# A change to a kernel

A Trainium2 kernel in Tile for eight cores. Each change is traced through the code before it is run; then its result is given, and at the end why.

## The inputs

From the reference program:

~~~python
kernel_name = 'mk_xattn_ffn_d1_seqx_r4_3042fd'
~~~

The reference program's inputs, by name, type and shape, before any split over the cores:

~~~text
x: bfloat16 [4, 512, 512]
ctx_2048: bfloat16 [4, 512, 512]
L0_ffn_Wr: bfloat16 [512, 8]
L0_ffn_Wg: bfloat16 [8, 512, 512]
L0_ffn_Wu: bfloat16 [8, 512, 512]
L0_ffn_Wd: bfloat16 [8, 512, 512]
~~~

## The kernel

This version passes the check below.

~~~python
from concourse import mybir, bass
from concourse.libnrt import (
    TRN2_NUM_CORES_PER_NODE,
    PhysicalAddress,
    get_dma_mask_from_physical,
    logical_to_physical_core_id,
)
from concourse.masks import make_identity
F = mybir.dt.float32
B = mybir.dt.bfloat16
U32 = mybir.dt.uint32
I32 = mybir.dt.int32
A = mybir.AluOpType
AF = mybir.ActivationFunctionType
X = mybir.AxisListType.X
C1 = 52
KC = 24576.0
def core_rank(phys, node):
    return [logical_to_physical_core_id(c, node, trn_type="TRN2") for c in range(TRN2_NUM_CORES_PER_NODE)].index(phys)
def route(phys, node, rank):
    me = core_rank(phys, node)
    dst = logical_to_physical_core_id(me - me % 8 + rank, node, trn_type="TRN2")
    return PhysicalAddress.from_phys(dst), get_dma_mask_from_physical(phys, dst)
def arms_needed():
    n = TRN2_NUM_CORES_PER_NODE
    maps = [[logical_to_physical_core_id(c, node, trn_type="TRN2") for c in range(n)] for node in range(4)]
    if all(m == maps[0] for m in maps):
        return n
    return 2 * n if maps[0] == maps[2] and maps[1] == maps[3] else 4 * n
def input_shard_spec():
    return {
        "x": (("core_a", "core_b"), "hbm", None),
        "ctx_2048": (("core_a", "core_b"), "hbm", None),
    }
def kernel(tc, ins, outs):
    nc = tc.nc
    out = outs[0]
    groups = [list(range(8))]
    with tc.sbuf_pool(name="sb", bufs=1) as sb, tc.psum_pool(name="ps", bufs=2) as pp:
        every = sb.tile([128, 2, 8, 2, 256], B, name="every")
        cx = [sb.tile([128, 2, n], B, name="cx%d" % n) for n in (512, 528)]
        ident = sb.tile([128, 128], B, name="ident")
        make_identity(nc, ident[:])
        nc.vector.memset(every[:, 0, 1:8].rearrange("p b c d -> p (b c d)").bitcast(F), 0.0)
        nc.gpsimd.memset(every[:, 1, 1:8].rearrange("p b c d -> p (b c d)").bitcast(F), 0.0)
        with tc.collective(replica_groups=groups, shared_outs=[every[:], cx[0][:], cx[1][:]], sems=10) as cc:
            with tc.manual_schedule():
                program(tc, ins, out, sb, pp, cc, every, cx, ident)
def program(tc, ins, out, sb, pp, cc, every, cx, ident):
        nc = tc.nc
        V, S, G, T = nc.vector, nc.scalar, nc.gpsimd, nc.tensor
        POOL = mybir.EngineType.Pool
        def psum(tag, shape, dt=F):
            return pp.tile(shape, dt, name="p" + tag, tag=tag)
        def warm(n, tag="mm"):
            p = psum(tag, [128, 512])
            for i in range(n):
                T.matmul(p[:], zf[:, 0:128], zf[:], start=True, stop=True)
        xb = sb.tile([128, 2, 512], B, name="xb")
        cb = sb.tile([128, 2, 512], B, name="cb")
        wr = sb.tile([128, 4, 9], B, name="wr")
        wg = sb.tile([128, 8, 4, 512], B, name="wg")
        wu = sb.tile([128, 8, 4, 512], B, name="wu")
        wd = sb.tile([128, 8, 4, 512], B, name="wd")
        for n in range(2):
            nc.sync.dma_start(out=cb[:, n], in_=ins["ctx_2048"][0, n * 128:n * 128 + 128])
        nc.sync.dma_start(out=xb[:], in_=ins["x"][0].rearrange("(a p) d -> p a d", p=128))
        nc.sync.dma_start(out=wr[:, :, 0:8], in_=ins["L0_ffn_Wr"][:].rearrange("(k p) e -> p k e", p=128))
        def load_gu(e):
            a = nc.sync.dma_start(out=wg[:, e], in_=ins["L0_ffn_Wg"][e].rearrange("(k p) f -> p k f", p=128))
            nc.sync.dma_start(out=wu[:, e], in_=ins["L0_ffn_Wu"][e].rearrange("(k p) f -> p k f", p=128))
            return a
        load_gu(0)
        load_gu(1)
        S.preload_act_table(AF.Sqrt)
        eps = sb.tile([128, 1], F, name="eps")
        V.memset(eps[:], 1e-5)
        zf = sb.tile([128, 512], B, name="zf")
        V.memset(zf[:], 0.0)
        sc9 = sb.tile([128, 2, 9], F, name="sc9")
        V.memset(sc9[:], 1.0)
        ones = sb.tile([128, 128], B, name="ones")
        G.memset(ones[:], 1.0)
        G.memset(wr[:, :, 8:9], -1.0 / 512)
        um = sb.tile([128, 128], B, name="um")
        G.affine_select(um[:], ones[:], [[1, 128]], A.is_gt, 0.0, base=0, channel_multiplier=-1)
        G.affine_select(um[:], um[:], [[1, 128]], A.not_equal, -128.0, base=0, channel_multiplier=-1)
        iop = sb.tile([128, 64], F, name="iop")
        G.iota(iop[:], [[1, 64]], base=-128, channel_multiplier=0, allow_small_or_imprecise_dtypes=True)
        G.memset(iop[:, C1:64], 4096.0)
        io8 = sb.tile([128, 8], U32, name="io8")
        G.iota(io8[:], [[1, 8]], base=0, channel_multiplier=0)
        sid = sb.tile([128, 1], F, name="sid")
        for h in range(2):
            G.iota(sid[64 * h:64 * h + 64], [[0, 1]], base=-128, channel_multiplier=1, allow_small_or_imprecise_dtypes=True)
            G.affine_select(sid[64 * h:64 * h + 64], sid[64 * h:64 * h + 64], [[0, 1]], A.is_ge, 4096.0,
                            base=C1 - 1, channel_multiplier=-1)
        hT = sb.tile([128, 8, 4, 2, 64], B, name="hT")
        warm(3)
        cam = sb.tile([128, 8], B, name="cam")
        st = sb.tile([128, 2, 6], F, name="st")
        mv = sb.tile([128, 2, 2], F, name="mv")
        nm1 = sb.tile([128, 2], F, name="nm1")
        sd1 = sb.tile([128, 2], F, name="sd1")
        rs1 = sb.tile([128, 2], F, name="rs1")
        xc = sb.tile([128, 2, 512], F, name="xc")
        cmx = sb.tile([8, 1], F, name="cmx")
        cdg = sb.tile([8, 8], B, name="cdg")
        csafe = sb.tile([128, 8], F, name="csafe")
        cs1 = sb.tile([128, 8], F, name="cs1")
        own = sb.tile([128, 1040], B, name="own")
        cdq0 = own[:, 1024:1040].bitcast(F)
        csum = sb.tile([128, 8], F, name="csum")
        xT = sb.tile([128, 4, 2, 128], B, name="xT")
        cmT = psum("g", [8, 128], B)
        cbp = psum("g", [128, 8])
        csp = psum("u", [128, 8])
        pxT = psum("u", [128, 4, 2, 128], B)
        for n in range(2):
            V.tensor_reduce(cam[:, 4 * n:4 * n + 4], cb[:, n].rearrange("p (k c) -> p k c", k=4), X, A.max,
                            apply_absolute_value=True)
        T.transpose(cmT[:], cam[:], ident[:])
        for k in range(4):
            for i in range(2):
                T.transpose(pxT[:, k, i], xb[:, i, k * 128:k * 128 + 128], ident[:])
        S.copy(xT[:], pxT[:])
        V.bn_stats(st[:, 0], xb[:, 0])
        V.tensor_reduce(cmx[:], cmT[:], X, A.max)
        V.bn_aggr(mv[:, 0], st[:, 0])
        V.tensor_scalar(cdg[:], ident[0:8, 0:8], cmx[:], None, A.mult)
        T.matmul(cbp[:], ones[0:8, :], cdg[:], start=True, stop=True)
        V.tensor_scalar(nm1[:, 0:1], mv[:, 0, 0:1], -1.0, None, A.mult)
        G.tensor_scalar(xc[:, 0], xb[:, 0], nm1[:, 0:1], 1.0, A.add, A.mult)
        V.bn_stats(st[:, 1], xb[:, 1])
        V.tensor_scalar(csafe[:], cbp[:], 1e-6, None, A.max)
        V.bn_aggr(mv[:, 1], st[:, 1])
        V.reciprocal(cs1[:], csafe[:])
        V.tensor_scalar(nm1[:, 1:2], mv[:, 1, 0:1], -1.0, None, A.mult)
        G.tensor_scalar(xc[:, 1], xb[:, 1], nm1[:, 1:2], 1.0, A.add, A.mult)
        V.tensor_scalar(cs1[:], cs1[:], 448.0, None, A.mult)
        V.tensor_scalar(cdq0, csafe[:], 1.0 / 448.0, None, A.mult)
        S.activation(sd1[:], mv[:, :, 1], AF.Sqrt, bias=eps[:], scale=1.0)
        V.reciprocal(rs1[:], sd1[:])
        for k in range(4):
            T.matmul(csp[:], ones[:], wr[:, k, 0:8], start=(k == 0), stop=(k == 3))
        warm(12)
        cq = sb.tile([128, 2, 2, 2, 128], F, name="cq")
        ct = sb.tile([128, 2, 512], B, name="ct")
        cd = sb.tile([128, 2, 512], B, name="cd")
        xq = sb.tile([128, 2, 4, 128], F, name="xq")
        xt = sb.tile([128, 2, 512], B, name="xt")
        xd = sb.tile([128, 2, 512], B, name="xd")
        xr = sb.tile([128, 2, 4, 128], B, name="xr")
        xv = sb.tile([128, 2, 4, 128], B, name="xv")
        xam = sb.tile([128, 2, 4], F, name="xam")
        xsafe = sb.tile([128, 2, 4], F, name="xsafe")
        xs1 = sb.tile([128, 2, 4], F, name="xs1")
        co = [own[:, 512 * h:512 * h + 512] for h in range(2)]
        cqf = [cq[:, h].rearrange("p a b c -> p (a b c)") for h in range(2)]
        xqf = [xq[:, h].rearrange("p b c -> p (b c)") for h in range(2)]
        xrf = [xr[:, h].rearrange("p b c -> p (b c)") for h in range(2)]
        rsb = rs1[:].unsqueeze(2).broadcast_to([128, 2, 4])
        def scale_act(o, i, s):
            S.activation(o, i, AF.Copy, scale=s)
        def scale_pool(o, i, s):
            G.tensor_scalar(o, i, s, 1.0, A.mult, A.mult)
        def times17(t, q):
            G.tensor_scalar(t, q, 17.0, 1.0, A.mult, A.mult)
        def absmax(i):
            V.tensor_reduce(xam[:, i], xc[:, i].rearrange("p (k c) -> p k c", k=4), X, A.max, apply_absolute_value=True)
        def rest(d, q, t):
            V.tensor_tensor(d, q, t, A.subtract)
        def join(r, t, d):
            V.tensor_tensor(r, t, d, A.add)
        def floor_ulp(r):
            return V.tensor_scalar(r, r, KC, KC, A.add, A.subtract)
        def cquant(h):
            for n in range(2):
                for kk in range(2):
                    k = 2 * h + kk
                    scale_act(cq[:, h, n, kk], cb[:, n, k * 128:k * 128 + 128], cs1[:, n * 4 + k:n * 4 + k + 1])
        cquant(1)
        times17(ct[:, 1], cqf[1])
        cquant(0)
        times17(ct[:, 0], cqf[0])
        G.tensor_tensor(cd[:, 0], cqf[0], ct[:, 0], A.subtract)
        absmax(0)
        absmax(1)
        V.tensor_tensor(xsafe[:], xam[:], rsb, A.mult)
        V.tensor_copy(csum[:], csp[:])
        V.tensor_scalar(xsafe[:], xsafe[:], 1e-4, None, A.max)
        V.reciprocal(xs1[:], xsafe[:])
        V.scalar_tensor_tensor(xs1[:], xs1[:], 448.0, rsb, A.mult, A.mult)
        for i in range(2):
            for k in range(4):
                scale_act(xq[:, i, k], xc[:, i, k * 128:k * 128 + 128], xs1[:, i, k:k + 1])
            if i == 1:
                S.activation(xt[:, 1], xqf[1], AF.Copy, scale=17.0)
        rest(cd[:, 1], cqf[1], ct[:, 1])
        join(co[1], ct[:, 1], cd[:, 1])
        V.tensor_scalar(sc9[:, :, 0:8].rearrange("p a (k h) -> p a k h", h=2),
                        xsafe[:].unsqueeze(3).broadcast_to([128, 2, 4, 2]), 1.0 / 448.0, None, A.mult)
        floor_ulp(co[1])
        V.tensor_scalar(xt[:, 0], xqf[0], 17.0, None, A.mult)
        join(co[0], ct[:, 0], cd[:, 0])
        last_round = floor_ulp(co[0])
        parts = ((1, slice(512, 1040)), (0, slice(0, 512)))
        for arm in tc.SwitchCoreId([POOL], n=arms_needed()):
            phys = int(arm) % TRN2_NUM_CORES_PER_NODE
            rank = arm.logical % 8
            for n, part in parts:
                for to in (rank ^ 1, rank):
                    pa, mask = route(phys, arm.node_id_4, to)
                    cc.remote_dma(cx[n][:, rank % 2], own[:, part], remote_sem=cc.sems[8 + n], pid=pa.pnc,
                                  routing_id=pa.rid, dma_engine_mask=mask)
        for n, part in parts:
            cc.wait_inc(cc.sems[8 + n], 32, acquire=[cx[n][:]])
        gate = load_gu(2)
        tc.add_manual_dep(gate.ins, last_round.ins.name,
                          mybir.DependencyInfo(mybir.DependencyClass.Sync, mybir.DependencyReason.DATA),
                          reason="the swap goes first")
        for e in range(3, 8):
            load_gu(e)
        for j in range(2):
            for e in range(8):
                nc.sync.dma_start(
                    out=wd[:, e, :, j * 256:(j + 1) * 256],
                    in_=ins["L0_ffn_Wd"][e, :, j * 256:(j + 1) * 256].rearrange("(k p) f -> p k f", p=128))
        cdqk = sb.tile([128, 4, 4], F, name="cdqk")
        mw = sb.tile([128, 4, 4, 9], F, name="mw")
        ms = sb.tile([128, 4, 9], F, name="ms")
        mhl = sb.tile([128, 4, 2, 9], B, name="mhl")
        wqT = sb.tile([128, 4, 4, 128], B, name="wqT")
        xrT = sb.tile([128, 4, 2, 128], B, name="xrT")
        xvT = sb.tile([128, 4, 2, 128], B, name="xvT")
        mp = psum("g", [128, 4, 4, 9])
        KS = (2, 3, 0, 1)
        def cblk(k, n):
            at = (n % 2) * 256 + (k % 2) * 128
            return cx[k // 2][:, n // 2, at:at + 128]
        cps = {}
        def cturn(k, tag):
            cps[k] = psum(tag, [128, 4, 128], B)
            for n in range(4):
                T.transpose(cps[k][:, n], cblk(k, n), ident[:])
        def cevac(k, eng, ns=range(4)):
            if eng is V:
                V.tensor_tensor(wqT[:, k], cps[k][:], cdqk[:, k].unsqueeze(2).broadcast_to([128, 4, 128]), A.mult)
            else:
                for n in ns:
                    scale_act(wqT[:, k, n], cps[k][:, n], cdqk[:, k, n:n + 1])
        def turn(dst, src, i, tag, eng):
            p = psum(tag, [128, 4, 128], B)
            for k in range(4):
                T.transpose(p[:, k], src[:, i, k], ident[:])
            if eng is V:
                V.tensor_copy(dst[:, :, i], p[:])
            else:
                S.copy(dst[:, :, i], p[:])
        def project(k):
            for n in range(4):
                T.matmul(mp[:, k, n], cblk(k, n), wr[:, n], start=True, stop=True)
        aps = [psum("mm", [128, 512]) for i in range(2)]
        def attn(i, ks):
            for k in ks:
                T.matmul(aps[i][:], xvT[:, k, i], wqT[:, k].rearrange("p a b -> p (a b)"), start=False,
                         stop=(k == KS[3]))
        warm(3, "u")
        project(2)
        project(3)
        cturn(2, "tp")
        cturn(3, "tp")
        warm(1, "u")
        project(0)
        project(1)
        for a in range(2):
            V.tensor_copy(cdqk[:, :, 2 * a:2 * a + 2],
                          cx[1][:, a, 512:528].bitcast(F).rearrange("p (n k) -> p k n", k=4))
        rest(xd[:, 0], xqf[0], xt[:, 0])
        join(xrf[0], xt[:, 0], xd[:, 0])
        rest(xd[:, 1], xqf[1], xt[:, 1])
        floor_ulp(xrf[0])
        join(xrf[1], xt[:, 1], xd[:, 1])
        V.tensor_tensor(mw[:], mp[:], cdqk[:].unsqueeze(3).broadcast_to([128, 4, 4, 9]), A.mult)
        floor_ulp(xrf[1])
        V.tensor_reduce(ms[:], mw[:].rearrange("p k n e -> p k e n"), X, A.add)
        for i in range(2):
            for k in range(4 - i):
                scale_pool(xv[:, i, k], xr[:, i, k], sc9[:, i, 2 * k:2 * k + 1])
        cevac(2, S)
        cevac(3, S)
        for i in range(2):
            T.matmul(aps[i][:], ident[:], xb[:, i], start=True, stop=False)
        rp = psum("g", [128, 2, 9, 9])
        for i in range(2):
            for k in range(4):
                T.matmul(rp[:, i, 8], xT[:, k, i], wr[:, k], start=(k == 0), stop=(k == 3))
        turn(xrT, xr, 0, "u", S)
        scale_act(xv[:, 1, 3], xr[:, 1, 3], sc9[:, 1, 6:7])
        V.tensor_copy(mhl[:, :, 0], ms[:])
        cturn(0, "tp")
        V.tensor_tensor(mhl[:, :, 1], ms[:], mhl[:, :, 0], A.subtract)
        turn(xrT, xr, 1, "u", V)
        cturn(1, "tp")
        cevac(0, S, (0, 1))
        turn(xvT, xv, 0, "u", S)
        cevac(0, S, (2, 3))
        for i in range(2):
            for k in range(4):
                T.matmul(rp[:, i, 2 * k:2 * k + 2], xrT[:, k, i], mhl[:, k], start=True, stop=True)
        cevac(1, V)
        attn(0, KS[:1])
        turn(xvT, xv, 1, "u", S)
        attn(0, KS[1:])
        attn(1, KS[:2])
        zs = sb.tile([128, 2, 9, 9], F, name="zs")
        V.tensor_tensor(zs[:], rp[:], sc9[:].unsqueeze(3).broadcast_to([128, 2, 9, 9]), A.mult)
        raw = sb.tile([128, 2, 9], F, name="raw")
        V.tensor_reduce(raw[:], zs[:].rearrange("p a g e -> p a e g"), X, A.add)
        z = sb.tile([128, 2, 8], F, name="z")
        top = sb.tile([128, 2, 8], F, name="top")
        idx = sb.tile([128, 2, 8], U32, name="idx")
        for i in range(2):
            V.scalar_tensor_tensor(z[:, i], csum[:], raw[:, i, 8:9], raw[:, i, 0:8], A.mult, A.add)
        for i in range(2):
            V.max(top[:, i], z[:, i])
        for i in range(2):
            V.max_index(idx[:, i], top[:, i], z[:, i])
        m12 = sb.tile([128, 2, 2, 8], F, name="m12")
        V.tensor_tensor(m12[:], io8[:].unsqueeze(1).unsqueeze(1).broadcast_to([128, 2, 2, 8]),
                        idx[:, :, 0:2].rearrange("p i j -> p j i").unsqueeze(3).broadcast_to([128, 2, 2, 8]), A.is_equal)
        mk = sb.tile([128, 2, 8], B, name="mk")
        V.tensor_tensor(mk[:], m12[:, 0], m12[:, 1], A.add)
        wsl = sb.tile([128, 8], F, name="wsl")
        G.memset(wsl[:], 0.0)
        G.memset(hT[:, :, :, :, C1:64], 0.0)
        most = sb.tile([128, 1], I32, name="most")
        pos = psum("g", [128, 2, 8])
        load = psum("u", [128, 2, 8])
        T.matmul(pos[:], um[:], mk[:], start=True, stop=True)
        T.matmul(load[:], ones[:], mk[:], start=True, stop=True)
        attn(1, KS[2:])
        warm(9, "tp")
        x2 = sb.tile([128, 2, 512], F, name="x2")
        x2n = sb.tile([128, 2, 512], B, name="x2n")
        st2 = sb.tile([128, 2, 6], F, name="st2")
        mv2 = sb.tile([128, 2, 2], F, name="mv2")
        sd2 = sb.tile([128, 2], F, name="sd2")
        rs2 = sb.tile([128, 2], F, name="rs2")
        nm2 = sb.tile([128, 2], F, name="nm2")
        poss = sb.tile([128, 2, 8], F, name="poss")
        def place(pr, at):
            V.tensor_tensor(pm[:, :, 2 * pr:2 * pr + 2], iop[:, 0:C1].unsqueeze(1).unsqueeze(1).broadcast_to([128, 2, 2, C1]),
                            at[:, :, 2 * pr:2 * pr + 2].unsqueeze(3).broadcast_to([128, 2, 2, C1]), A.is_equal)
        pm = sb.tile([128, 2, 8, C1], B, name="pm")
        pt = sb.tile([128, 2, 4, 128], B, name="pt")
        V.bn_stats(st2[:, 0], aps[0][:])
        V.bn_aggr(mv2[:, 0], st2[:, 0])
        place(0, pos)
        V.bn_stats(st2[:, 1], aps[1][:])
        S.copy(x2[:, 0], aps[0][:])
        V.bn_aggr(mv2[:, 1], st2[:, 1])
        S.activation(sd2[:], mv2[:, :, 1], AF.Sqrt, bias=eps[:], scale=1.0)
        S.copy(x2[:, 1], aps[1][:])
        S.preload_act_table(AF.Silu)
        V.tensor_reduce(most[:], load[:].rearrange("p a e -> p (a e)"), X, A.max)
        V.reciprocal(rs2[:], sd2[:])
        V.scalar_tensor_tensor(nm2[:], mv2[:, :, 0], -1.0, rs2[:], A.mult, A.mult)
        def norm(eng, i, c):
            eng.tensor_scalar(x2n[:, i, c], x2[:, i, c], rs2[:, i:i + 1], nm2[:, i:i + 1], A.mult, A.add)
        norm(G, 0, slice(0, 384))
        norm(V, 0, slice(384, 512))
        norm(V, 1, slice(0, 512))
        V.tensor_copy(poss[:], pos[:])
        mrs = []
        for i in range(2):
            mr = sb.tile([128, 4, 2, 64], B, name="mr%d" % i)
            mk3 = mk[:, i].rearrange("p (a b) -> p a b", b=2)
            for h in range(2):
                G.tensor_copy(mr[:, :, h], mk3[:, :, h if i == 0 else 1 - h].unsqueeze(2).broadcast_to([128, 4, 64]))
            mrs.append(mr)
        xg = sb.tile([128, 4, 4, 4, C1], B, name="xg")
        def gather(pr):
            for h in range(2):
                gp = [psum(("tp", "mm")[i], [128, 2, 2, C1]) for i in range(2)]
                for i in range(2):
                    for k in (2 * h, 2 * h + 1):
                        T.matmul(gp[i][:, k % 2], x2n[:, i, k * 128:k * 128 + 128], pm[:, i, 2 * pr:2 * pr + 2],
                                 start=True, stop=True)
                S.copy(xg[:, 2 * h:2 * h + 2, pr, 0:4:3], gp[0][:])
                V.tensor_copy(xg[:, 2 * h:2 * h + 2, pr, 1:3], gp[1][:])
        gap = sb.tile([128, 2], F, name="gap")
        th = sb.tile([128, 2], F, name="th")
        w12 = sb.tile([128, 2, 2], F, name="w12")
        wm = sb.tile([128, 2, 2, 8], F, name="wm")
        wts = sb.tile([128, 2, 8], B, name="wts")
        def route_weights():
            V.tensor_tensor(gap[:], top[:, :, 0], top[:, :, 1], A.subtract)
            V.scalar_tensor_tensor(gap[:], gap[:], 0.5, rs2[:], A.mult, A.mult)
            S.activation(th[:], gap[:], AF.Tanh)
            V.tensor_scalar(w12[:, 0], th[:], 0.5, 0.5, A.mult, A.add)
            V.tensor_scalar(w12[:, 1], th[:], -0.5, 0.5, A.mult, A.add)
            V.tensor_tensor(wm[:], m12[:], w12[:].unsqueeze(3).broadcast_to([128, 2, 2, 8]), A.mult)
            V.tensor_tensor(wts[:], wm[:, 0], wm[:, 1], A.add)
        def slot_weights():
            wsp = psum("mm", [128, 8])
            for e in range(8):
                for h in range(2):
                    i = h if e % 2 == 0 else 1 - h
                    T.matmul(wsp[64 * h:64 * h + C1, e:e + 1], pm[:, i, e], wts[:, i, e:e + 1], start=True, stop=True)
            for h in range(2):
                V.tensor_copy(wsl[64 * h:64 * h + C1], wsp[64 * h:64 * h + C1])
        def return_map(i):
            ptp = psum("mm", [128, 4, 128])
            for q in range(4):
                T.matmul(ptp[:, q], mrs[i][:, q].rearrange("p a b -> p (a b)"), um[:], start=True, stop=True)
            V.tensor_scalar(pt[:, i], ptp[:], sid[:], None, A.is_equal)
        yp = sb.tile([128, 2, 4, 2, 256], B, name="yp")
        def gate_up(e):
            pr, par = e // 2, e % 2
            pg = psum("g", [128, 4, 2 * C1])
            pu = psum("u", [128, 4, 2 * C1])
            for w, p in ((wg, pg), (wu, pu)):
                for f in range(4):
                    for k in range(4):
                        T.matmul(p[:, f], w[:, e, k, f * 128:f * 128 + 128],
                                 xg[:, k, pr, 2 * par:2 * par + 2].rearrange("p a b -> p (a b)"),
                                 start=(k == 0), stop=(k == 3))
            sg = sb.tile([128, 4, 2 * C1], B, name="sg", bufs=2)
            S.activation(sg[:], pg[:], AF.Silu)
            V.tensor_tensor(hT[:, e, :, :, 0:C1], pu[:].rearrange("p f (a b) -> p f a b", a=2),
                            sg[:].rearrange("p f (a b) -> p f a b", a=2), A.mult)
        def down(j, e):
            pr, par = e // 2, e % 2
            if j and e == 7:
                for c, eng in ((0, V), (1, S)):
                    py = psum(("g", "u")[c], [128, 128])
                    for f in range(4):
                        T.matmul(py[:], hT[:, e, f].rearrange("p a b -> p (a b)"),
                                 wd[:, e, f, 256 + c * 128:256 + c * 128 + 128], start=(f == 0), stop=(f == 3))
                    for p, at in ((slice(0, 64), par), (slice(64, 128), 1 - par)):
                        o = yp[p, j, pr, at, c * 128:c * 128 + 128]
                        if c:
                            S.activation(o, py[p], AF.Copy, scale=wsl[p, e:e + 1])
                        else:
                            V.tensor_scalar(o, py[p], wsl[p, e:e + 1], None, A.mult)
                return
            py = psum(("g", "u", "tp")[e % 3], [128, 256])
            for f in range(4):
                T.matmul(py[:], hT[:, e, f].rearrange("p a b -> p (a b)"), wd[:, e, f, j * 256:j * 256 + 256],
                         start=(f == 0), stop=(f == 3))
            for p, at in ((slice(0, 64), par), (slice(64, 128), 1 - par)):
                if e % 2:
                    V.tensor_scalar(yp[p, j, pr, at], py[p], wsl[p, e:e + 1], None, A.mult)
                else:
                    S.activation(yp[p, j, pr, at], py[p], AF.Copy, scale=wsl[p, e:e + 1])
        def combine(j):
            po = [psum("mm", [128, 256]) for i in range(2)]
            for qs in ((0, 1, 2), (3,)):
                for i in range(2):
                    for q in qs:
                        T.matmul(po[i][:], pt[:, i, q], yp[:, j, q, i], start=(q == 0), stop=(q == 3))
            for i in range(2):
                V.tensor_tensor(every[:, j, 0, i], po[i][:], x2[:, i, j * 256:j * 256 + 256], A.add)
        REST = 128 - C1
        def spill():
            iox = sb.tile([128, REST], F, name="iox")
            G.iota(iox[:], [[1, REST]], base=C1 - 128, channel_multiplier=0, allow_small_or_imprecise_dtypes=True)
            sp = sb.tile([128, 16], F, name="spos")
            px = sb.tile([128, REST], B, name="px")
            pxt = sb.tile([128, 128], B, name="pxt")
            xe = sb.tile([128, 4, REST], B, name="xe")
            he = sb.tile([128, 4, REST], B, name="he")
            se = sb.tile([128, 4, REST], B, name="se")
            ye = sb.tile([128, 512], B, name="ye")
            we = sb.tile([128, 1], F, name="we")
            def one(i, e):
                V.tensor_scalar(px[:], iox[:], sp[:, bass.ds(i * 8 + e, 1)], None, A.is_equal)
                tg = psum("tp", [128, 4, REST])
                for k in range(4):
                    T.matmul(tg[:, k], x2n[:, bass.ds(i, 1), k * 128:k * 128 + 128].rearrange("p a c -> p (a c)"),
                             px[:], start=True, stop=True)
                V.tensor_copy(xe[:], tg[:])
                tp = psum("mm", [128, 128], B)
                T.transpose(tp[0:REST], px[:], ident[:])
                V.tensor_copy(pxt[0:REST], tp[0:REST])
                tw = psum("mm", [128, 1])
                T.matmul(tw[0:REST], px[:], wts[:, bass.ds(i, 1), bass.ds(e, 1)].rearrange("p a e -> p (a e)"),
                         start=True, stop=True)
                V.tensor_copy(we[0:REST], tw[0:REST])
                pg = psum("g", [128, 4, REST])
                pu = psum("u", [128, 4, REST])
                for w, p in ((wg, pg), (wu, pu)):
                    for f in range(4):
                        for k in range(4):
                            T.matmul(p[:, f], w[:, bass.ds(e, 1), k, f * 128:f * 128 + 128].rearrange(
                                "p a c -> p (a c)"), xe[:, k], start=(k == 0), stop=(k == 3))
                S.activation(se[:], pg[:], AF.Silu)
                V.tensor_tensor(he[:], pu[:], se[:], A.mult)
                ty = psum("tp", [128, 512])
                for f in range(4):
                    T.matmul(ty[0:REST], he[:, f], wd[:, bass.ds(e, 1), f].rearrange("p a c -> p (a c)"),
                             start=(f == 0), stop=(f == 3))
                S.activation(ye[0:REST], ty[0:REST], AF.Copy, scale=we[0:REST])
                to = psum("mm", [128, 512])
                T.matmul(to[:], pxt[0:REST], ye[0:REST], start=True, stop=True)
                mine = x2[:, bass.ds(i, 1)].rearrange("p a c -> p (a c)")
                V.tensor_tensor(mine, to[:], mine, A.add)
            at = psum("g", [128, 16])
            T.matmul(at[:], um[:], mk[:].rearrange("p a e -> p (a e)"), start=True, stop=True)
            V.tensor_copy(sp[:], at[:])
            cnt = sb.tile([128, 16], I32, name="cnt")
            V.tensor_copy(cnt[:], load[:].rearrange("p a e -> p (a e)"))
            route_weights()
            with tc.For_i(0, 2, 1) as i:
                with tc.For_i(0, 8, 1) as e:
                    count = nc.values_load(cnt[0:1, bass.ds(i * 8 + e, 1)], min_val=0, max_val=128)
                    with tc.If(count > C1):
                        one(i, e)
        gather(0)
        deepest = nc.values_load(most[0:1, 0:1], min_val=0, max_val=128)
        with tc.If(deepest > C1):
            spill()
        for pr in range(1, 4):
            place(pr, poss)
        for e in range(8):
            gate_up(e)
            if e in (0, 2, 4):
                gather(e // 2 + 1)
            elif e == 1:
                route_weights()
            elif e == 5:
                slot_weights()
            elif e > 5:
                return_map(e - 6)
        of = out[:].flatten_outer_dims().rearrange("(r a p) d -> p r a d", r=8, p=128)
        pieces = [[(slice(64 * h, 64 * h + 64), a) for a in range(2) for h in range(2)] for j in range(2)]
        def collect(j):
            for arm in tc.SwitchCoreId([POOL], n=arms_needed()):
                phys = int(arm) % TRN2_NUM_CORES_PER_NODE
                rank = arm.logical % 8
                if rank:
                    pa, mask = route(phys, arm.node_id_4, 0)
                    for n, (h, a) in enumerate(pieces[j]):
                        cc.remote_dma(every[h, j, rank, a], every[h, j, 0, a], remote_sem=cc.sems[4 * j + n], pid=pa.pnc,
                                      routing_id=pa.rid, dma_engine_mask=mask)
                else:
                    cc.wait_entry_barrier(synchronizes=[every[:, j]])
                    n = 0
                    for r in range(1, 8):
                        src = logical_to_physical_core_id(arm.logical + r, arm.node_id_4, trn_type="TRN2")
                        n += bin(get_dma_mask_from_physical(src, phys)).count("1")
                    for m, (h, a) in enumerate(pieces[j]):
                        cc.wait_inc(cc.sems[4 * j + m], n, acquire=[every[h, j, 1:8, a]])
            cols = slice(j * 256, j * 256 + 256)
            nc.sync.dma_start(out=of[:, 0, :, cols], in_=every[:, j, 0])
            for h, a in pieces[j]:
                nc.sync.dma_start(out=of[h, 1:8, a, cols], in_=every[h, j, 1:8, a])
        for e in range(8):
            down(0, e)
        down(1, 0)
        combine(0)
        collect(0)
        for e in range(1, 8):
            down(1, e)
        combine(1)
        collect(1)
~~~

## The check

Each version is built for the chip and then run in the instruction-level simulator with its race detector on. The run must end, and the outputs must be finite and agree with the reference within bounds. A version can fail by a data race, a semaphore race, a deadlock, NaN or inf, wrong values, a read of memory that it has not written, or a refusal by the build. The simulator fills memory that was never written with NaN and refuses most reads of bytes that still belong to an earlier tile. Tile gives a tile its slot at its first write; tiles of one tag take their slots in the order in which the code first writes them, while other ready work may be reordered; a deadlock over slots is found when the kernel is built.

## Change 1, to the kernel above

~~~diff
--- before.py
+++ after.py
@@ -114,23 +114,24 @@
         xT = sb.tile([128, 4, 2, 128], B, name="xT")
         cmT = psum("g", [8, 128], B)
         cbp = psum("g", [128, 8])
-        csp = psum("u", [128, 8])
-        pxT = psum("u", [128, 4, 2, 128], B)
+        csp = psum("tp", [128, 8])
+        pxT = [psum("u", [128, 2, 2, 128], B) for h in range(2)]
         for n in range(2):
             V.tensor_reduce(cam[:, 4 * n:4 * n + 4], cb[:, n].rearrange("p (k c) -> p k c", k=4), X, A.max,
                             apply_absolute_value=True)
         T.transpose(cmT[:], cam[:], ident[:])
         for k in range(4):
             for i in range(2):
-                T.transpose(pxT[:, k, i], xb[:, i, k * 128:k * 128 + 128], ident[:])
-        S.copy(xT[:], pxT[:])
+                T.transpose(pxT[k // 2][:, k % 2, i], xb[:, i, k * 128:k * 128 + 128], ident[:])
+        S.copy(xT[:, 0:2], pxT[0][:])
         V.bn_stats(st[:, 0], xb[:, 0])
         V.tensor_reduce(cmx[:], cmT[:], X, A.max)
         V.bn_aggr(mv[:, 0], st[:, 0])
         V.tensor_scalar(cdg[:], ident[0:8, 0:8], cmx[:], None, A.mult)
+        V.tensor_scalar(nm1[:, 0:1], mv[:, 0, 0:1], -1.0, None, A.mult)
+        S.activation(xc[:, 0], xb[:, 0], AF.Identity, bias=nm1[:, 0:1], scale=1.0)
+        S.copy(xT[:, 2:4], pxT[1][:])
         T.matmul(cbp[:], ones[0:8, :], cdg[:], start=True, stop=True)
-        V.tensor_scalar(nm1[:, 0:1], mv[:, 0, 0:1], -1.0, None, A.mult)
-        G.tensor_scalar(xc[:, 0], xb[:, 0], nm1[:, 0:1], 1.0, A.add, A.mult)
         V.bn_stats(st[:, 1], xb[:, 1])
         V.tensor_scalar(csafe[:], cbp[:], 1e-6, None, A.max)
         V.bn_aggr(mv[:, 1], st[:, 1])
@@ -334,13 +335,25 @@
         wsl = sb.tile([128, 8], F, name="wsl")
         G.memset(wsl[:], 0.0)
         G.memset(hT[:, :, :, :, C1:64], 0.0)
+        mrs = []
+        for i in range(2):
+            mr = sb.tile([128, 4, 2, 64], B, name="mr%d" % i)
+            mk3 = mk[:, i].rearrange("p (a b) -> p a b", b=2)
+            for h in range(2):
+                G.tensor_copy(mr[:, :, h], mk3[:, :, h if i == 0 else 1 - h].unsqueeze(2).broadcast_to([128, 4, 64]))
+            mrs.append(mr)
         most = sb.tile([128, 1], I32, name="most")
         pos = psum("g", [128, 2, 8])
         load = psum("u", [128, 2, 8])
         T.matmul(pos[:], um[:], mk[:], start=True, stop=True)
         T.matmul(load[:], ones[:], mk[:], start=True, stop=True)
         attn(1, KS[2:])
-        warm(9, "tp")
+        warm(4, "tp")
+        ptp = [psum("gu"[i], [128, 4, 128]) for i in range(2)]
+        for i in range(2):
+            for q in range(4):
+                T.matmul(ptp[i][:, q], mrs[i][:, q].rearrange("p a b -> p (a b)"), um[:], start=True, stop=True)
+        warm(3, "tp")
         x2 = sb.tile([128, 2, 512], F, name="x2")
         x2n = sb.tile([128, 2, 512], B, name="x2n")
         st2 = sb.tile([128, 2, 6], F, name="st2")
@@ -372,13 +385,6 @@
         norm(V, 0, slice(384, 512))
         norm(V, 1, slice(0, 512))
         V.tensor_copy(poss[:], pos[:])
-        mrs = []
-        for i in range(2):
-            mr = sb.tile([128, 4, 2, 64], B, name="mr%d" % i)
-            mk3 = mk[:, i].rearrange("p (a b) -> p a b", b=2)
-            for h in range(2):
-                G.tensor_copy(mr[:, :, h], mk3[:, :, h if i == 0 else 1 - h].unsqueeze(2).broadcast_to([128, 4, 64]))
-            mrs.append(mr)
         xg = sb.tile([128, 4, 4, 4, C1], B, name="xg")
         def gather(pr):
             for h in range(2):
@@ -411,10 +417,7 @@
             for h in range(2):
                 V.tensor_copy(wsl[64 * h:64 * h + C1], wsp[64 * h:64 * h + C1])
         def return_map(i):
-            ptp = psum("mm", [128, 4, 128])
-            for q in range(4):
-                T.matmul(ptp[:, q], mrs[i][:, q].rearrange("p a b -> p (a b)"), um[:], start=True, stop=True)
-            V.tensor_scalar(pt[:, i], ptp[:], sid[:], None, A.is_equal)
+            V.tensor_scalar(pt[:, i], ptp[i][:], sid[:], None, A.is_equal)
         yp = sb.tile([128, 2, 4, 2, 256], B, name="yp")
         def gate_up(e):
             pr, par = e // 2, e % 2
@@ -506,7 +509,7 @@
                 T.matmul(to[:], pxt[0:REST], ye[0:REST], start=True, stop=True)
                 mine = x2[:, bass.ds(i, 1)].rearrange("p a c -> p (a c)")
                 V.tensor_tensor(mine, to[:], mine, A.add)
-            at = psum("g", [128, 16])
+            at = psum("tp", [128, 16])
             T.matmul(at[:], um[:], mk[:].rearrange("p a e -> p (a e)"), start=True, stop=True)
             V.tensor_copy(sp[:], at[:])
             cnt = sb.tile([128, 16], I32, name="cnt")
@@ -523,6 +526,8 @@
             spill()
         for pr in range(1, 4):
             place(pr, poss)
+        for i in range(2):
+            return_map(i)
         for e in range(8):
             gate_up(e)
             if e in (0, 2, 4):
@@ -531,8 +536,6 @@
                 route_weights()
             elif e == 5:
                 slot_weights()
-            elif e > 5:
-                return_map(e - 6)
         of = out[:].flatten_outer_dims().rearrange("(r a p) d -> p r a d", r=8, p=128)
         pieces = [[(slice(64 * h, 64 * h + 64), a) for a in range(2) for h in range(2)] for j in range(2)]
         def collect(j):
~~~

### Trace

**Step 1. Hunks in order.**
- Prologue: `csp` moves from tag `u` to `tp`. `pxT` becomes two `u` tiles [128,2,2,128] bf16. The copy to `xT` is split, `nm1[:, 0:1]` moves up, and centring of `xc[:, 0]` goes from Pool `tensor_scalar` to ScalarE `Identity` with a bias.
- Routing: the `mrs` block moves up to just after the `hT` memset.
- `warm(9, "tp")` becomes `warm(4)`, eight matmuls into `ptp[0]` (tag `g`) and `ptp[1]` (tag `u`), then `warm(3)`.
- The old `mrs` block is removed.
- `return_map(i)` only compares `ptp[i]` with `sid`. Its `mm` tile is gone.
- Spill: `at` moves from `g` to `tp`.
- `return_map(0)` and `return_map(1)` now run before the expert loop, no longer after experts 6 and 7.

**Step 2. Do the split transposes cover `xT`?**
- `pxT[k // 2][:, k % 2, i]`: k=0 gives tile 0 row 0, k=1 tile 0 row 1, k=2 tile 1 row 0, k=3 tile 1 row 1, each for i=0,1.
- `S.copy(xT[:, 0:2], pxT[0][:])` and `S.copy(xT[:, 2:4], pxT[1][:])` have equal shapes and keep k.
- Each tile is 2·2·128·2 = 1024 bytes, inside one 2 KiB bank. All of `xT[:, k, i]` is written before `T.matmul(rp[:, i, 8], xT[:, k, i], ...)`.
- Could ScalarE read `pxT[0]` while TensorE writes `pxT[1]`? The two are live together in the two `u` slots, so they are different banks.

**Step 3. Slots of `u` and `tp` in the prologue.**
- `u`: `pxT[0]`, `pxT[1]`, then `warm(3, "u")`. That third tile waits for the first S copy, which needs only the transposes. No cycle.
- `tp`: `csp` is the first, then `cturn(2)`, `cturn(3)`. The third tile may need the slot of `csp`, whose reader `V.tensor_copy(csum[:], csp[:])` precedes the swap in V's code. The `cturn` transposes need `cx`, which arrives after the swap. This closes at the `csum` line.

**Step 4. The ScalarE centring.**
- `S.activation(xc[:, 0], xb[:, 0], AF.Identity, bias=nm1[:, 0:1], scale=1.0)` computes x + nm1 in fp32. The old form was (x + nm1)·1.0, so the values agree.
- The bias is a [128,1] fp32 operand in SBUF, the input bf16, the output fp32 SBUF: all legal. The Trainium skill, on ScalarE activation LUTs, names cheap filler functions (relu, copy, identity) present in every set, so the preloaded Sqrt set serves.
- Who writes `nm1[:, 0:1]`? V does, one line earlier, after `bn_aggr(mv[:, 0])`.
- Does S waiting for V close a ring? V reaches `nm1` after `cmx` (needs `cmT` from T) and `cdg`. T's path to `cmT` needs only `cam` and `ident`. `cbp` needs `cdg`, not S. No ring.
- `xc[:, 1]` stays on Pool; `absmax(0)` reads the S result through a tracked dependency.

**Step 5. Early `mrs`.**
- `mk` is written by `V.tensor_tensor(mk[:], m12[:, 0], m12[:, 1], A.add)` before the moved block. The Pool copies read only SBUF.
- i=0: h=0 takes column 0, h=1 column 1; i=1 swapped. Unchanged.
- T waits for Pool's `mr`, Pool for V's `mk`, V for `rp`. The `rp` matmuls lie earlier on T. No ring.

**Step 6. `ptp` slots at first write.**
- `g` order: ..., `rp`, `pos`, `ptp[0]`. The third needs the slot of `rp`, last read by `V.tensor_tensor(zs[:], rp[:], ...)`, upstream of `mk`.
- `u` order: ..., `turn(xvT, xv, 1)`, `load`, `ptp[1]`. It takes the turn's slot, last read by an S copy that `attn(1, ...)` already needs.
- Each `ptp` is 4·128·4 = 2048 bytes, exactly one bank. The four matmuls write disjoint column blocks and each finishes its sum, so clearing bits, as the Trainium skill's PSUM page describes it, loses no data.
- The two `warm` tiles on `tp` follow `cps[0]` and `cps[1]`, evacuated by `cevac(0, S, ...)` and `cevac(1, V)`.

**Step 7. Do the held `ptp` tiles starve anything before `return_map`?**
- `gather(0)` uses `tp` and `mm` only.
- Spill, tag `g`: `ptp[0]` holds one slot. `pos` holds the other until `V.tensor_copy(poss[:], pos[:])`, before the If. `pg` in `one` takes that slot; one live `pg` per trip suffices. `at` no longer competes.
- Spill, tag `u`: `ptp[1]` holds one slot, `load` the other. `load` is last read by `V.tensor_copy(cnt[:], load[:]...)` inside the If, ahead of the loops. `pu` in `one` must take that slot after this read.
- By code order the read precedes the first `pu` write, and the read depends only on `load`. In data terms there is no ring. Whether the builder frees, inside the branch, a tile made outside it is not in the printed lines; this is the tightest place.
- Spill, tag `tp`: `at` is read into `sp` before the loop; `tg` is read into `xe` before `ty`. Two slots suffice.
- Spill, tag `mm`: `tp`, `tw`, `to` as before, each copied out in turn.

**Step 8. After the spill.**
- V does `place(1..3)`, then `pt[:, 0]` and `pt[:, 1]` from `ptp`, each one PSUM input and one SBUF pointer scalar.
- `gate_up(0)`: `pg` and `pu` take the free slots of `g` and `u`. `gate_up(1)` takes the `ptp` slots once `return_map` has read them; V's reads stand before the first gate product in V's code, so V never waits for expert 1 first.
- `gate_up(7)`: ordinary alternation. `mm` now has fewer tiles: gathers, `wsp`, then `combine`.
- `pt` is read only in `combine`, after both writes. `spill` changes `x2`, not `mk` or `um`, so the early product gives the same map.

**Step 9. Collective part.** No semaphore, remote write or `every` slice is touched. The first swap still sends `own` after `floor_ulp`, and `cdq0` keeps its writer.

**Step 10. Weighing.** No value changes, no unwritten read and no new unordered access was found. The riskiest new access is `pu` in the spill, with both `u` slots taken on entry; the `cnt` copy of `load` ahead of the loops closes it as printed. A slot deadlock at build would be the first alternative, should that release wait for the end of the If. The forecast is that the version passes.

Verdict before the run: it passes the check (chance of passing: 64 in 100).

### Result

The version deadlocked.

~~~text
concourse.bass_interp.DeadlockException: Deadlock detected!
Tile pu_1654 (needed by I-1578, BassTileConditionalBlock from kernel.py::525) is waiting for a slot of tag 'u' of pool 'ps' (bufs=2); all of that tag's slots are held by pu_1491, pu_1502.
If the tiles on a line above must be live at the same time, raise bufs= for their tag or give some of them another tag.
Core 0, ins I-1698, InstTensorTensor from kernel.py::366 deadlocked waiting for instruction I-1578, BassTileConditionalBlock from kernel.py::525 to start in instruction I-1698
Core 0, ins I-1699, InstTensorTensor from kernel.py::366 deadlocked waiting for instruction I-1698, InstTensorTensor from kernel.py::366 to start in instruction I-1699
Core 0, ins I-1700, InstTensorTensor from kernel.py::366 deadlocked waiting for instruction I-1699, InstTensorTensor from kernel.py::366 to start in instruction I-1700
Core 0, ins I-1701, InstTensorScalarPtr from kernel.py::420 deadlocked waiting for instruction I-1700, InstTensorTensor from kernel.py::366 to start in instruction I-1701
Core 0, ins I-1702, InstTensorScalarPtr from kernel.py::420 deadlocked waiting for instruction I-1701, InstTensorScalarPtr from kernel.py::420 to start in instruction I-1702
Core 0, ins I-1705, InstMatmult from kernel.py::429 deadlocked waiting for instruction I-1655, InstMatmult from kernel.py::499 to start in instruction I-1705
Core 0, ins I-1705, InstMatmult from kernel.py::429 deadlocked waiting for instruction I-1578, BassTileConditionalBlock from kernel.py::525 to start in instruction I-1705
Core 0, ins I-1706, InstMatmult from kernel.py::429 deadlocked waiting for instruction I-1705, InstMatmult from kernel.py::429 to start in instruction I-1706
Core 0, ins I-1706, InstMatmult from kernel.py::429 deadlocked waiting for instruction I-1655, InstMatmult from kernel.py::499 to start in instruction I-1706
Core 0, ins I-1707, InstMatmult from kernel.py::
~~~

## Trying a fix

The block I-1578 (line 525, the spill's If) needs a `u` slot for pu_1654, likely `pu` in `one`. By first-write order the holders pu_1491 and pu_1502 are likely `load` and `ptp[1]`. `load` is last read by the `cnt` copy inside the block; step 7 counted on that read to free it, but the block still waits. `ptp[0]` and `ptp[1]` are read at line 420 (I-1701, I-1702), and those compares wait, through the `place` instructions, for I-1578. That closes the ring. The change set it off by writing `ptp[1]` on tag `u` before the If while `return_map` reads it after the If. The message is cut after I-1707. The repair can release one `u` slot before the block. Reading both `ptp` tiles there also releases `ptp[0]` in `g`, and adds no instruction, unlike hoisting the spill's `cnt` copy.

~~~diff
--- before.py
+++ after.py
@@ -522,4 +522,6 @@
                         one(i, e)
         gather(0)
+        for i in range(2):
+            return_map(i)
         deepest = nc.values_load(most[0:1, 0:1], min_val=0, max_val=128)
         with tc.If(deepest > C1):
@@ -527,6 +529,4 @@
         for pr in range(1, 4):
             place(pr, poss)
-        for i in range(2):
-            return_map(i)
         for e in range(8):
             gate_up(e)
~~~

On entry to the If, `load` alone holds a `u` slot, and both `g` slots are free, so `pu` and `pg` fit. The moved compares need only `ptp`, `sid` and `pt`, all independent of the spill, so the map is unchanged. The remaining risk is a fault that the build error hid, chiefly the ScalarE centring or `at` on `tp`; `at` is read before the loops, and `tg` is read into `xe` before `ty`. Passing is likely. Chance of passing: 87 in 100.

The patched version passed the check.

The run confirms that reading `ptp` ahead of the If removes the deadlock, and that nothing hidden behind it fails the check; it was not run on a chip. The patch cures the fault for the check and keeps the change. It gives up only the compares' place after the If. The implication in the text before the run that hoisting would add an instruction to the code is false: hoisting the `cnt` copy, the other place, adds none either but runs it on every path.

## Why change 1 failed

Tile schedules an `If` as one unit, so a tile made outside it whose last reader is inside keeps its slot while the block waits to be placed. The rule is Tile's, and the message confirms the block as the waiter. Before the change `load` was read inside the block too, but `return_map` took its tile from `mm`, after the block, so the second `u` slot was free on entry.

On a chip. The build stops while the instructions are being ordered, so no program exists and nothing reaches a chip.

The trace in hindsight. Step 7 went wrong. It named the right place, "both `u` slots taken on entry" as step 10 puts it, but reasoned: "By code order the read precedes the first `pu` write" and "In data terms there is no ring." Both sentences hold for the code order and the data, but they do not decide the slot: resting the release on them treats instructions in the branch as separately scheduled.

Step 7 then said that the release "is not in the printed lines", and step 10 nonetheless let the inner copy close it. Neither step set the other holder, `ptp[1]`, against its reader after the block. Step 8's claim that `gate_up(0)` finds a free `u` slot also rested on the release of `load`, which never comes because the block cannot be scheduled.

Step 7's treatment of `pos` was right, since `V.tensor_copy(poss[:], pos[:])` stands before the block. The patched version gives `ptp[0]` and `ptp[1]` the same protection, and no second fault showed.

To carry over. When a change keeps a pool tile live across a Tile `If`, count each tag's slots at block entry: a tile whose last reader is inside the block still counts as held, as does one whose reader waits for the block, and a tile first written inside needs a slot left over.
